# A change to a kernel

A Trainium2 kernel in raw Bass. Each change is traced through the code before it is run; then its result is given, and at the end why.

## The inputs

From the reference program:

~~~python
kernel_name = 'mk_adj_preln_d2_adj_r2_7d0e90'
~~~

The reference program's inputs, by name, type and shape:

~~~text
x: float32 [16, 512, 128]
adj: float32 [512, 512]
L0_gnn_alpha_train: float32 [512]
L0_gnn_w: float32 [128, 128]
L0_gnn_d: float32 [128]
L0_gnn_fc_in_w: float32 [128, 128]
L0_gnn_fc_in_b: float32 [128]
L1_gnn_Wc: float32 [128, 128]
L1_gnn_bc: float32 [128]
L1_gnn_g1: float32 [128]
L1_gnn_be1: float32 [128]
L1_gnn_Wq: float32 [128, 128]
L1_gnn_Wk: float32 [128, 128]
L1_gnn_Wv: float32 [128, 128]
L1_gnn_Wo: float32 [128, 128]
L1_gnn_bo: float32 [128]
L1_gnn_g2: float32 [128]
L1_gnn_be2: float32 [128]
L1_gnn_W1: float32 [128, 256]
L1_gnn_b1: float32 [256]
L1_gnn_W2: float32 [256, 128]
L1_gnn_b2: float32 [128]
L1_gnn_g3: float32 [128]
L1_gnn_be3: float32 [128]
~~~

## The kernel

This version passes the check below. Parts that the changes do not touch are left out, as marked.

~~~python
from contextlib import ExitStack
from math import comb
import concourse.bass as bass
from concourse import mybir
F32 = mybir.dt.float32
F32R = mybir.dt.float32r
BF16 = mybir.dt.bfloat16
ALU = mybir.AluOpType
ACT = mybir.ActivationFunctionType
AX = mybir.AxisListType
BATCH, N, D = 16, 512, 128
P = 128
NT = N // P
STEPS = 8
# ... lines 15 to 20 left out
GROUP = 3
# ... lines 22 to 31 left out
def rounds(eng, body, first_full, after_full, last, first=0):
# ... lines 33 to 43 left out
def two_layers(nc, x, adj, alpha, w, d, fc_w, fc_b, Wc, bc, g1, be1, Wq, Wk, Wv, Wo, bo, g2, be2, W1, b1, W2, b2,
# ... lines 45 to 47 left out
    with ExitStack() as whole:
        def tensor(ctx, name, shape, dt=F32):
            return ctx.enter_context(nc.sbuf_tensor(name, shape, dt))
        def sem(name):
            return whole.enter_context(nc.semaphore(name))
        psum = [whole.enter_context(nc.psum_tensor(f"bank{i}", [P, N], F32)) for i in range(8)]
        waited = (sem("dve_waited"), sem("pool_waited"))
        y = tensor(whole, "y", [P, BATCH * N])
        adjT = tensor(whole, "adjT", [P, NT, N])
        mask = tensor(whole, "mask", [P, NT, N], BF16)
        ident = tensor(whole, "ident", [P, P])
# ... lines 59 to 61 left out
        one = Shared()
        one.row_in = tensor(whole, "row_in", [1, ROWS, D])
        one.bc_all = tensor(whole, "bc_all", [P, ROWS, D])
        one.Wcs = tensor(whole, "W_c", [P, D])
        one.Wqs = tensor(whole, "W_q", [P, D])
        one.Wks = tensor(whole, "W_k", [P, D])
        one.Wvs = tensor(whole, "W_v", [P, D])
        one.Wos = tensor(whole, "W_o", [P, D])
        one.W1s = tensor(whole, "W1s", [P, HID])
        one.W2s = tensor(whole, "W2s", [P, HT, D])
        one.b1s = tensor(whole, "b1s", [P, HT])
        one.stats = tensor(whole, "stats_a", [P, NT, 6])
        one.mv = tensor(whole, "mv_a", [P, NT, 2])
        one.var_eps = tensor(whole, "ve_a", [P, NT])
        one.rstd = [tensor(whole, f"rstd_a{i}", [P, NT]) for i in range(2)]
        one.minus_one = tensor(whole, "minus_one", [P, NT])
        one.mean_rstd = tensor(whole, "mean_rstd_a", [P, NT])
        one.shift = [tensor(whole, f"shift_a{i}", [P, NT]) for i in range(2)]
        one.h = [tensor(whole, f"h{i}", [P, NT, D]) for i in range(2)]
        one.y, one.Lnorm, one.ident, one.exponent = y, adjT, ident, exponent
# ... lines 82 to 101 stand in the diff
        one.weights_loaded = sem("weights_loaded")
        one.mlp_loaded = sem("mlp_loaded")
        one.rows_spread = sem("rows_spread")
        one.rows_copied = sem("rows_copied")
        one.minus_set = sem("minus_set")
        one.stats_ready = sem("a_stats")
        one.mv_ready = sem("a_mv")
        one.pool_step = sem("a_pool")
        one.scales = sem("a_scales")
        one.h_ready = sem("h_ready")
        one.conv_psum, one.conv_ready, one.z_psum, one.z_ready = (
            sem(n) for n in ("conv_psum", "conv_ready", "z_psum", "z_ready"))
        one.b_stats_ready, one.b_mv_ready, one.b_pool = sem("b_stats"), sem("b_mv"), sem("b_pool")
        one.z_std_ready, one.z_gain_ready, one.z_norm_ready, one.x1_ready, one.x1_bo_ready = (
            sem(n) for n in ("z_std_ready", "z_gain_ready", "z_norm_ready", "x1_ready", "x1_bo_ready"))
        one.x1T_psum, one.x1T_ready = sem("x1T_psum"), sem("x1T_ready")
        one.q_psum, one.q_hi_ready, one.q_lo_ready = sem("q_psum"), sem("q_hi_ready"), sem("q_lo_ready")
        one.k_psum, one.k_hi_ready, one.k_lo_ready = sem("k_psum"), sem("k_hi_ready"), sem("k_lo_ready")
        one.v_psum, one.v_copied = sem("v_psum"), sem("v_copied")
        one.q_written, one.k_written = ([sem(f"{n}_written{i}") for i in range(2)] for n in "qk")
        one.stacked = [sem(f"stacked{i}") for i in range(2)]
        layer0(nc, whole, tensor, sem, psum, x_dram, adj, alpha, w, d, fc_w, fc_b,
               (bc, g1, be1, bo, g2, be2, b2, g3, be3), (Wc, Wq, Wk, Wv, Wo), (W1, W2, b1), one,
               y, adjT, mask, ident, ones, exponent, two_over_lam, waited)
        layer1(nc, whole, tensor, sem, psum, one, out_dram, y, adjT, mask, ident, ones, exponent, two_over_lam, waited)
def inverse_root(pool, b, mv, mv_ready, var_eps, rstd, pool_step, used_sem, used, exponent, pool_waited):
# ... lines 128 to 131 left out
    pool.tensor_scalar(var_eps[:, :], mv[:, :, 1], EPS, None, ALU.add).then_inc(pool_step, 1)
# ... lines 133 to 143 left out
def normalise(act, one, b, s, t):
# ... lines 145 to 147 left out
    act.activation(one.h[s][:, t, :], one.y[:, bass.ds(b * N + t * D, D)], ACT.Relu,
                   scale=one.rstd[s][:, t:t + 1], bias=one.shift[s][:, t:t + 1]).then_inc(one.h_ready, 1)
# ... lines 150 to 155 left out
    last = pe.matmul(bank[:, :], one.h[s][:, k, :], one.Lnorm[:, k, :], start=k == 0, stop=k == NT - 1)
    if k == NT - 1:
        last.then_inc(one.conv_psum, 1)
def conv_out(act, one, bank, b):
    act.wait_ge(one.conv_psum, b + 1)
    act.activation(one.convT[:, :], bank[:, :], ACT.Copy).then_inc(one.conv_ready, 1)
# ... lines 162 to 164 left out
        last = pe.matmul(bank[:, t * D:(t + 1) * D], one.convT[:, t * P:(t + 1) * P], one.Wcs[:, :],
                         start=True, stop=True)
    last.then_inc(one.z_psum, 1)
def z_out(dve, one, bank, b):
    dve.wait_ge(one.z_psum, b + 1)
    at_least(dve, one.z_std_ready, b)
    dve.tensor_tensor(out=one.z[:, :, :], in0=bank[:, :].rearrange("p (t d) -> p t d", d=D),
                      in1=all_tiles(one, BC), op=ALU.add).then_inc(one.z_ready, 1)
# ... lines 173 to 175 left out
        last = dve.bn_stats(stats[:, t, :], source(t))
# ... lines 177 to 181 left out
        last = dve.bn_aggr(mv[:, t, :], stats[:, t, :])
# ... lines 183 to 192 left out
        last = dve.tensor_scalar(out[:, t, :], source[:, t, :], mv[:, t, 0:1], rstd[:, t:t + 1],
                                 ALU.subtract, ALU.mult)
# ... lines 195 to 202 left out
def norm_z(pool, one, b):
# ... lines 204 to 208 left out
    pool.tensor_tensor(out=one.z_norm[:, :, :], in0=one.z_gain[:, :, :], in1=all_tiles(one, BE1),
                       op=ALU.add).then_inc(one.z_norm_ready, 1)
def residual(dve, one, b, s):
# ... lines 212 to 214 left out
    dve.scalar_tensor_tensor(out=flat(one.x1[s]), in0=flat(one.z_norm), scalar=0.0, in1=flat(one.h[s]),
                             op0=ALU.max, op1=ALU.add).then_inc(one.x1_ready, 1)
# ... lines 217 to 219 left out
        last = pe.transpose(bank[:, t * P:(t + 1) * P], one.x1[s][:, t, :], one.ident[:, :])
    last.then_inc(one.x1T_psum, 1)
def x1T_out(act, one, bank, b):
    act.wait_ge(one.x1T_psum, b + 1)
    at_least(act, one.v_psum, b)
    act.activation(one.x1T[:, :], bank[:, :], ACT.Copy).then_inc(one.x1T_ready, 1)
def k_product(pe, one, bank, b):
    pe.wait_ge(one.x1T_ready, b + 1)
    pe.matmul(bank[:, :], one.Wks[:, :], one.x1T[:, :], start=True, stop=True).then_inc(one.k_psum, 1)
def q_product(pe, one, bank, b):
    pe.matmul(bank[:, :], one.Wqs[:, :], one.x1T[:, :], start=True, stop=True).then_inc(one.q_psum, 1)
def v_product(pe, one, bank, b):
    for t in range(NT):
        last = pe.matmul(bank[:, t * D:(t + 1) * D], one.x1T[:, t * P:(t + 1) * P], one.Wvs[:, :],
                         start=True, stop=True)
    last.then_inc(one.v_psum, 1)
def k_hi_out(act, one, bank, b, s, half):
    act.wait_ge(one.k_psum, b + 1)
    if not (isinstance(b, int) and b == 0):
        act.wait_ge(one.k_written[1 - s], 16 * (half + s))
    act.activation(one.k_parts[:, 0, :], bank[:, :], ACT.Copy).then_inc(one.k_hi_ready, 1)
def q_hi_out(act, one, bank, b, s, half):
    act.wait_ge(one.q_psum, b + 1)
    if not (isinstance(b, int) and b == 0):
        act.wait_ge(one.q_written[1 - s], 16 * (half + s))
    act.activation(one.q_parts[:, 0, :], bank[:, :], ACT.Copy, scale=-float(HD) ** -0.5).then_inc(one.q_hi_ready, 1)
# ... lines 246 to 254 left out
def v_out(act, one, bank, b, s):
    act.wait_ge(one.v_psum, b + 1)
    act.activation(flat(one.v[s]), bank[:, :], ACT.Copy).then_inc(one.v_copied, 1)
# ... lines 258 to 269 left out
def layer0(nc, whole, tensor, sem, psum, x_dram, adj, alpha, w, d, fc_w, fc_b, rows, weights, mlp, one,
           y, adjT, mask, ident, ones, exponent, two_over_lam, waited):
    dve_waited, pool_waited = waited
    with ExitStack() as ctx:
        def sb(name, shape, dt=F32):
            return tensor(ctx, name, shape, dt)
# ... lines 276 to 279 left out
        P3T = sb("P3T", [P, NT, N])
        a_exp = sb("a_exp", [P, NT])
        a_one = sb("a_one", [P, NT])
        a_sig = sb("a_sig", [P, NT])
        edge_scale = sb("edge_scale", [P, NT])
# ... lines 285 to 299 stand in the diff
        diagonal = sb("diagonal", [P, NT, D], BF16)
        trace_part = sb("trace_part", [P, 1])
        trace = sb("trace", [P, 1])
# ... lines 303 to 312 left out
        x_in = [sb(f"x_in{i}", [P, NT, D]) for i in range(2)]
# ... lines 314 to 320 left out
        x_bias = sb("x_bias", [P, NT, D])
        x0_parts = [[sb(f"x0_{part}{i}", [P, NT, D], F32R) for part in ("hi", "lo")] for i in range(2)]
        T_parts = [[[sb(f"T{m}_{part}{i}", [P, N], F32R) for part in ("hi", "lo")] for m in range(GROUP)]
                   for i in range(2)]
        C2 = sb("C2", [P, NT, D])
        Y1 = sb("Y1", [P, NT, D])
        with ExitStack() as early:
            A, Pn, PT, P2T = (tensor(early, n, [P, NT, N]) for n in ("A", "Pn", "PT", "P2T"))
        PT_hi, P2T_hi, PT_lo, P2T_lo = (sb(n, [P, NT, N], F32R) for n in ("PT_hi", "P2T_hi", "PT_lo", "P2T_lo"))
# ... lines 330 to 349 left out
        P2_psum = sem("P2_psum")
# ... lines 351 to 353 left out
        U_psum = sem("U_psum")
        U_ready = sem("U_ready")
        beta_ready = sem("beta_ready")
        rows_psum = sem("rows_psum")
        rows_ready = sem("rows_ready")
        bias_psum = sem("bias_psum")
        bias_ready = sem("bias_ready")
# ... lines 361 to 378 left out
        T_psum = [sem(f"T{m}_psum") for m in range(GROUP)]
        T_hi_ready, T_lo_ready = ([sem(f"T{m}_{part}_ready") for m in range(GROUP)] for part in ("hi", "lo"))
        x0_hi_ready, x0_lo_ready = sem("x0_hi_ready"), sem("x0_lo_ready")
        PT_hi_ready, PT_lo_ready, B_hi_ready, B_lo_ready = (
            sem(n) for n in ("PT_hi_ready", "PT_lo_ready", "B_hi_ready", "B_lo_ready"))
        C_psum = sem("C_psum")
        C2_ready = sem("C2_ready")
        Y1_psum = sem("Y1_psum")
        Y1_ready = sem("Y1_ready")
# ... lines 388 to 401 left out
        def diagonal_of(tile):
            a = tile[:, :, 0:D]
            step = list(map(list, a.ap))
            step[1][0] += D
            return bass.AP(tensor=a.tensor, offset=a.offset, ap=step)
        with nc.Block() as block:
# ... lines 408 to 439 left out
            def _(pool):
                pool.memset(ident[:, :], 0.0).then_inc(consts_set, 1)
# ... lines 442 to 445 left out
                pool.affine_select(out=ident[:, :], in_=ident[:, :], compare_op=ALU.not_equal, fill=1.0, base=0,
                                   pattern=[[-1, P]], channel_multiplier=1).then_inc(ident_ready, 1)
                def scales(b, s):
# ... lines 449 to 451 left out
                    pool.tensor_scalar(var_eps[s][:, :], mv[s][:, :, 1], EPS, None, ALU.add).then_inc(ln_pool, 1)
# ... lines 453 to 463 left out
                def round_(r, s, half):
# ... lines 465 to 468 left out
                    if within(r, 0, BATCH - 2):
                        scales(r + 1, 1 - s)
                    if isinstance(r, int) and r == BATCH - 1:
# ... lines 472 to 480 stand in the diff
                z_root(pool, one, 1)
                norm_z(pool, one, 1)
                h_scales(pool, one, 2, 0)
            @block.tensor
            def _(pe):
                pe.wait_ge(ident_ready, 1)
                pe.wait_ge(loaded, 16 * NT)
                for mt in range(NT):
                    for nt in range(NT):
                        last = pe.transpose(psum[mt][:, nt * P:(nt + 1) * P], A[:, nt, mt * P:(mt + 1) * P],
                                            ident[:, :])
                    last.then_inc(adjT_psum, 1)
                pe.wait_ge(small_loaded, 16 * 5)
                pe.transpose(psum[4][:, 0:D], w_in[:, :], ident[:, :]).then_inc(wT_psum, 1)
# ... lines 495 to 497 left out
                for mt in range(NT):
                    pe.wait_ge(adjT_ready, mt + 1)
                    for nt in range(NT):
                        last = pe.transpose(psum[mt][:, nt * P:(nt + 1) * P], Pn[:, nt, mt * P:(mt + 1) * P],
                                            ident[:, :])
                    last.then_inc(PT_psum, 1)
                for k in range(1, STEPS + 1):
                    pe.wait_ge(power_ready, k)
                    pe.matmul(psum[5][:, 0:D + 1], W, powers[:, k - 1, :], start=True,
                              stop=True).then_inc(power_psum, 1)
                pe.wait_ge(PT_ready, NT)
                for mt in range(NT):
                    for k in range(NT):
                        last = pe.matmul(psum[mt][:, :], Pn[:, k, mt * P:(mt + 1) * P], PT[:, k, :],
# ... lines 512 to 514 left out
                pe.matmul(SQ_BANK[:, 0:1], ones[:, :], row_sum[:, :], start=True, stop=True).then_inc(sum_psum, 1)
                pe.wait_ge(power_ready, STEPS + 1)
                for k in range(STEPS + 1):
                    last = pe.matmul(FW(k), fc_in[:, :],
# ... lines 519 to 534 stand in the diff
                                         start=k == 0, stop=k == NT - 1)
                    last.then_inc(P3_psum, 1)
# ... lines 537 to 553 stand in the diff
                for c in range(3):
                    cols = min(N, ROWS * D - c * N)
                    pe.matmul(psum[1 + c][:, 0:cols], ones[0:1, :], row_flat[:, c * N:c * N + cols], start=True,
                              stop=True).then_inc(one.rows_spread, 1)
# ... lines 558 to 561 left out
                def square(q, s, mt, bank=SQ_BANK):
                    if mt == 0:
                        pe.wait_ge(trace_step, 3 * q + 1)
                    elif bank is SQ_BANK:
                        pe.wait_ge(square_ready, NT * q + mt)
                    for k in range(NT):
                        last = pe.matmul(bank[:, :], Sq[s][:, k, mt * P:(mt + 1) * P], Sq[s][:, k, :],
                                         start=k == 0, stop=k == NT - 1)
                    last.then_inc(square_psum, 1)
                def node_product(bank, s, power_parts):
                    for k in range(NT):
                        for n, (x, p) in enumerate(products(x0_parts[s], power_parts)):
                            last = pe.matmul(bank[:, :], x[:, k, :], p[:, k, :], start=k == 0 and n == 0,
                                             stop=k == NT - 1 and n == 2)
                    return last
                def early(r, at):
                    step = (r - (BATCH - 2), at) if isinstance(r, int) else None
                    if step == (0, 1):
                        pe.wait_ge(v_ready, 1)
                        for nt in range(NT):
                            for k in range(NT):
                                last = pe.matmul(SQ_BANK[:, nt:nt + 1], S[:, k, nt * P:(nt + 1) * P], v[:, k:k + 1],
                                                 start=k == 0, stop=k == NT - 1)
                        last.then_inc(Sv_psum, 1)
                    if step == (0, 2):
                        pe.wait_ge(Sv_step, 3)
                        pe.matmul(SQ_BANK[:, NT:NT + 2], ones[:, :], quotient[:, :], start=True,
                                  stop=True).then_inc(quotient_psum, 1)
                    if step == (1, 0):
                        pe.wait_ge(one.weights_loaded, 16 * 5)
                        pe.wait_ge(lam_step, 6 + NT)
                        for k in range(NT):
                            conv(pe, one, SQ_BANK, 0, 0, k)
                    if step == (1, 1):
                        conv_weights(pe, one, SQ_BANK, 0)
                    if step == (1, 3):
                        pe.wait_ge(one.z_ready, 1)
                        for k in range(NT):
                            conv(pe, one, SQ_BANK, 1, 1, k)
                    if step == (1, 4):
                        conv_weights(pe, one, SQ_BANK, 1)
                        x1_transpose(pe, one, psum[4], 0, 0)
                    if step == (2, 5):
                        k_product(pe, one, psum[5], 0)
                        q_product(pe, one, psum[6], 0)
                    if step == (2, 4):
                        v_product(pe, one, psum[4], 0)
                def round_(r, s, half):
                    enters, leaves, squares = within(r, 0, BATCH - 1), within(r, 1, BATCH), within(r, 0, BATCH - 3)
# ... lines 611 to 617 stand in the diff
                        for nt in range(NT):
                            at_least(pe, y_ready, NT * (r - 2) + nt + 1)
                            if nt == 1:
                                early(r, 5)
                            for m in range(GROUP):
                                for n, (t, b) in enumerate(products(T_parts[1 - s][m], B_parts)):
                                    last = pe.matmul(psum[nt][:, 0:GROUP * D], t[:, nt * P:(nt + 1) * P],
                                                     b[:, m, :, :].rearrange("p i d -> p (i d)"),
                                                     start=m == 0 and n == 0, stop=m == GROUP - 1 and n == 2,
                                                     skip_group_check=True)
                            last.then_inc(C_psum, 1)
                    if squares:
                        trace_sum(q)
                    early(r, 0)
                    if enters:
                        pe.wait_ge(x0_ready, r + 1)
                        at_least(pe, T_lo_ready[0], r)
                        for nt in range(NT):
                            last = pe.transpose(psum[4][:, nt * P:(nt + 1) * P], x0[:, nt, :], ident[:, :])
                        last.then_inc(T_psum[0], 1)
                        pe.wait_ge(x0_lo_ready, r + 1)
                        pe.wait_ge(PT_lo_ready, 1)
# ... lines 640 to 652 stand in the diff
                            for k in range(NT):
                                last = pe.matmul(psum[nt][:, D:2 * D], P3T[:, k, nt * P:(nt + 1) * P], C2[:, k, :],
                                                 start=False, stop=k == NT - 1, skip_group_check=True)
                            last.then_inc(Y1_psum, 1)
                    early(r, 2)
                    if squares:
                        square(q, qs, 1)
                    if first:
# ... lines 661 to 665 left out
                    early(r, 3)
                    if squares:
                        square(q, qs, 2)
                    if first:
                        bias_part()
                    if leaves:
                        pe.wait_ge(Y1_ready, NT * r)
                        for nt in range(NT):
                            for k in range(NT):
                                last = pe.matmul(psum[nt][:, 0:D], P3T[:, k, nt * P:(nt + 1) * P], Y1[:, k, :],
                                                 start=False, stop=k == NT - 1, skip_group_check=True)
                            last.then_inc(Y0_psum, 1)
                    early(r, 4)
                    if squares:
                        square(q, qs, 3)
                    if squares_again(r):
# ... lines 682 to 688 stand in the diff
                        pe.wait_ge(square_ready, NT * (q + 2))
                rounds(pe, round_, 2, BATCH - 2, BATCH + 1)
            @block.scalar
            def _(act):
                act.wait_ge(small_loaded, 16 * 5)
                act.activation(a_exp[:, :], alpha_in[:, :], ACT.Exp, scale=-1.0).then_inc(alpha_exp, 1)
                for mt in range(NT):
                    act.wait_ge(adjT_psum, mt + 1)
                    act.activation(adjT[:, mt, :], psum[mt][:, :], ACT.Copy).then_inc(adjT_ready, 1)
                for mt in range(NT):
                    act.wait_ge(PT_psum, mt + 1)
                    act.activation(PT[:, mt, :], psum[mt][:, :], ACT.Copy).then_inc(PT_ready, 1)
                for mt in range(NT):
                    act.wait_ge(P2_psum, mt + 1)
                    act.activation(P2T[:, mt, :], psum[mt][:, :], ACT.Copy).then_inc(P2_ready, 1)
                def enter(b, s):
# ... lines 705 to 708 left out
                    for t in range(NT):
                        last = act.activation(x0[:, t, :], x_in[s][:, t, :], ACT.Relu,
                                              scale=rstd[s][:, t:t + 1], bias=shift_ln[s][:, t:t + 1])
                    last.then_inc(x0_ready, 1)
                    act.wait_ge(x0_ready, b + 1)
                    act.activation(x0_parts[s][0][:, :, :], x0[:, :, :], ACT.Copy).then_inc(x0_hi_ready, 1)
                act.wait_ge(PT_ready, NT)
                act.wait_ge(S_ready, 3)
                act.activation(PT_parts[0][:, :, :], PT[:, :, :], ACT.Copy).then_inc(PT_hi_ready, 1)
                enter(0, 0)
                for mt in range(NT):
                    act.wait_ge(P3_psum, mt + 1)
                    act.activation(P3T[:, mt, :], psum[mt][:, :], ACT.Copy).then_inc(P3_ready, 1)
                act.wait_ge(P2_ready, NT)
                act.activation(P2T_parts[0][:, :, :], P2T[:, :, :], ACT.Copy).then_inc(PT_hi_ready, 1)
                def T_hi(m, b, s):
                    act.wait_ge(T_psum[m], b + 1)
                    act.activation(T_parts[s][m][0][:, :], psum[4 + m][:, :], ACT.Copy).then_inc(T_hi_ready[m], 1)
                def square_out(q, s, mt, bank=SQ_BANK):
# ... lines 728 to 730 left out
                    act.activation(Sq[1 - s][:, mt, :], bank[:, :], ACT.Copy,
                                   scale=trace_inv2[:, 0:1]).then_inc(square_ready, 1)
                def round_(r, s, half):
# ... lines 734 to 746 stand in the diff
                        T_hi(0, r, s)
# ... lines 748 to 757 stand in the diff
                    if squares:
                        square_out(q, qs, 1)
                    if within(r, 0, BATCH - 2):
# ... lines 761 to 763 left out
                    if last_rounds == 0:
                        for t in range(NT):
                            normalise(act, one, 1, 1, t)
                    if last_rounds == 1:
                        conv_out(act, one, SQ_BANK, 1)
                        x1T_out(act, one, psum[4], 0)
                    if last_rounds == 2:
# ... lines 771 to 779 left out
                act.wait_ge(B_step, STEPS + 1 + n_B)
                act.activation(B_parts[0][:, :, :, :], B[:, :, :, :], ACT.Copy).then_inc(B_hi_ready, 1)
                rounds(act, round_, 2, BATCH - 2, BATCH + 1)
            @block.vector
            def _(dve):
                dve.wait_ge(alpha_exp, 1)
                dve.tensor_scalar(a_one[:, :], a_exp[:, :], 1.0, None, ALU.add).then_inc(dve_setup, 1)
# ... lines 787 to 790 left out
                dve.tensor_scalar(self_scale[:, :], a_sig[:, :], -0.5 * DT, 1.0 - DT, ALU.mult,
                                  ALU.add).then_inc(dve_setup, 1)
# ... lines 793 to 798 left out
                for t in range(NT):
                    block_t = Pn[:, t, t * P:(t + 1) * P]
                    dve.wait_ge(P_ready, NT)
                    dve.scalar_tensor_tensor(out=block_t, in0=ident[:, :], scalar=self_scale[:, t:t + 1],
                                             in1=block_t, op0=ALU.mult, op1=ALU.add).then_inc(P_ready, 1)
# ... lines 804 to 815 left out
                dve.tensor_copy(powers[:, 1, D:D + 1], psum[5][:, D:D + 1]).then_inc(power_ready, 1)
                for k in range(2, STEPS + 1):
                    dve.wait_ge(power_psum, k)
                    dve.tensor_copy(powers[:, k, :], psum[5][:, 0:D + 1]).then_inc(power_ready, 1)
                dve.memset(U[:, :, 0:1], 1.0).then_inc(U_ready, 1)
                dve.wait_ge(power_ready, STEPS + 1)
# ... lines 822 to 825 left out
                dve.tensor_tensor(out=S[:, :, :], in0=A[:, :, :], in1=adjT[:, :, :], op=ALU.add).then_inc(S_ready, 1)
                dve.wait_ge(S_ready, 1)
                dve.tensor_reduce(row_sum[:, :], S[:, :, :].rearrange("p t n -> p (t n)"), AX.X,
                                  ALU.add).then_inc(S_ready, 1)
# ... lines 830 to 844 left out
                dve.tensor_reduce(U[:, :, 1], Pn[:, :, :], AX.X, ALU.add).then_inc(U_ready, 1)
# ... lines 846 to 848 left out
                for j in range(STEPS + 1):
# ... lines 850 to 852 left out
                    dve.tensor_scalar(B[:, j % GROUP, j // GROUP, :], FW(k),
                                      float(comb(STEPS, j)), None, ALU.mult).then_inc(B_step, 1)
                for i in range(STEPS):
                    for j in range(STEPS - i):
# ... lines 857 to 860 left out
                        dve.scalar_tensor_tensor(out=Bj, in0=powers[:, i, 0:D], scalar=DT * comb(i + j, j), in1=Bj,
                                                 op0=ALU.mult, op1=ALU.add).then_inc(B_step, 1)
                dve.wait_ge(sum_psum, 1)
                dve.tensor_scalar(shift[:, :], SQ_BANK[:, 0:1], 0.5 / N, TINY, ALU.mult,
                                  ALU.add).then_inc(S0_ready, 1)
# ... lines 866 to 869 left out
                for t in range(NT):
                    dve.scalar_tensor_tensor(out=Sq[0][:, t, t * P:(t + 1) * P], in0=ident[:, :],
                                             scalar=shift[:, 0:1], in1=S[:, t, t * P:(t + 1) * P],
                                             op0=ALU.mult, op1=ALU.add).then_inc(S0_ready, 1)
                dve.wait_ge(S0_ready, 3 + NT)
                dve.tensor_tensor_reduce(diagonal[:, :, :], diagonal_of(Sq[0]).bitcast(F32), ident_tiles, 1.0, 0.0, ALU.mult,
                                         ALU.add, trace_part[:, :]).then_inc(trace_part_ready, 1)
# ... lines 877 to 886 left out
                def early(r, at):
                    step = (r - (BATCH - 2), at) if isinstance(r, int) else None
                    if step == (0, 0):
                        for b in range(2):
                            y_moments(dve, one, b)
                        dve.tensor_reduce(v[:, :], Sq[0][:, :, :].bitcast(F32), AX.X, ALU.add).then_inc(v_ready, 1)
                    if step == (0, 1):
# ... lines 894 to 899 left out
                        dve.tensor_tensor_reduce(scratch4[:, :], v[:, :], v[:, :], 1.0, 0.0, ALU.mult, ALU.add,
                                                 quotient[:, 1:2]).then_inc(Sv_step, 1)
                    if step == (0, 2):
# ... lines 903 to 907 left out
                        dve.tensor_scalar(lam[:, :], quotient_all[:, 0:1], den_inv[:, 0:1], 1e-8, ALU.mult,
                                          ALU.add).then_inc(lam_step, 1)
# ... lines 910 to 917 left out
                        for t in range(NT):
                            own = adjT[:, t, t * P:(t + 1) * P]
                            dve.tensor_tensor(out=own, in0=own, in1=ident[:, :], op=ALU.subtract).then_inc(lam_step, 1)
                    if step == (1, 1):
                        z_out(dve, one, SQ_BANK, 0)
                        z_moments(dve, one, 0)
                    if step == (1, 3):
                        z_standard(dve, one, 0)
                    if step == (1, 4):
                        residual(dve, one, 0, 0)
# ... lines 928 to 934 stand in the diff
                        y_moments(dve, one, 2)
                def trace_out(q):
                    dve.wait_ge(trace_psum, q + 1)
# ... lines 938 to 944 left out
                def trace_parts(q, s):
                    dve.wait_ge(square_ready, NT * (q + 1))
                    dve.tensor_tensor_reduce(diagonal[:, :, :], diagonal_of(Sq[1 - s]).bitcast(F32), ident_tiles, 1.0,
                                             0.0, ALU.mult, ALU.add, trace_part[:, :]).then_inc(trace_part_ready, 1)
                def round_(r, s, half):
                    enters, leaves, squares = within(r, 0, BATCH - 1), within(r, 1, BATCH), within(r, 0, BATCH - 3)
                    q, qs = first_squaring(r, s)
# ... lines 952 to 964 stand in the diff
                    early(r, 2)
                    if enters:
                        T_lo(2, r, s)
                    early(r, 3)
# ... lines 969 to 972 left out
                    if leaves:
                        dve.wait_ge(x_bias_ready, r)
                        for nt in range(NT):
                            dve.wait_ge(Y0_psum, NT * (r - 1) + nt + 1)
                            dve.tensor_tensor(out=y[:, bass.ds((r - 1) * N + nt * D, D)], in0=psum[nt][:, 0:D],
                                              in1=x_bias[:, nt, :], op=ALU.add).then_inc(y_ready, 1)
                    early(r, 4)
                    if squares:
                        trace_parts(q, qs)
# ... lines 982 to 1004 stand in the diff
                    dve.tensor_tensor(out=parts[1][:, :, :], in0=whole_power[:, :, :],
# ... lines 1006 to 1012 stand in the diff
                    dve.tensor_copy(one.bc_all[:, :, :].rearrange("p r d -> p (r d)")[:, c * N:c * N + cols],
                                    psum[1 + c][:, 0:cols]).then_inc(one.rows_copied, 1)
                rounds(dve, round_, 2, BATCH - 2, BATCH + 1)
# ... lines 1016 to 1024 left out
TURNED = 8
# ... lines 1026 to 1029 left out
def layer1(nc, whole, tensor, sem, psum, one, out_dram, y, adjT, mask, ident, ones, exponent, two_over_lam, waited):
    dve_waited, pool_waited = waited
    x2 = tensor(whole, "x2", [P, BATCH * N])
    bc_all = one.bc_all
    Wos, W1s, W2s, b1s = one.Wos, one.W1s, one.W2s, one.b1s
    with ExitStack() as ctx:
        def sb(name, shape, dt=F32):
            return tensor(ctx, name, shape, dt)
# ... lines 1038 to 1040 left out
        one.x1[1], one.v[1] = sb("x1_1", [P, NT, D]), sb("v_1", [P, NT, D])
        x1 = one.x1
        x1_bo = [sb(f"x1_bo{i}", [P, NT, D]) for i in range(2)]
        one.q_stack[1], one.k_stack[1] = (sb(f"{n}_stack1", [P, HEADS, N], F32R) for n in "qk")
# ... lines 1045 to 1073 left out
        with nc.Block() as block:
# ... lines 1075 to 1078 left out
            def _(pool):
                def add_bo(b, s):
                    pool.wait_ge(x1_ready, b + 1)
                    at_least(pool, z2_ready, b - 1)
                    pool.tensor_tensor(out=x1_bo[s][:, :, :], in0=x1[s][:, :, :], in1=all_tiles(one, BO),
                                       op=ALU.add).then_inc(x1_bo_ready, 1)
                def round_(r, s, half):
                    enters, attends, leaves = parts(r)
# ... lines 1087 to 1108 left out
            def _(pe):
# ... lines 1110 to 1146 left out
                def round_(r, s, half):
                    enters, attends, leaves = parts(r)
# ... lines 1149 to 1199 left out
            def _(act):
                def copy_turned(batch, u):
                    act.wait_ge(turned_psum, UNITS * batch + u + 1)
                    act.activation(probT[u % TURNED][:, :, :].rearrange("p t n -> p (t n)"), psum[2 + u % 2][:, :],
                                   ACT.Copy).then_inc(copied_act, 1)
                def round_(r, s, half):
                    enters, attends, leaves = parts(r)
                    a, e = r - 1, r - 2
                    for u in range(UNITS):
                        if attends:
# ... lines 1210 to 1212 left out
                            act.activation(prob[u % RING][:, :], prob[u % RING][:, :], ACT.Exp,
                                           bias=low[:, u % TURNED:u % TURNED + 1], scale=-1.0,
# ... lines 1215 to 1231 left out
                        if u == AT_SPREAD_OUT and leaves:
                            act.wait_ge(spread_psum, e + 1)
                            at_least(act, oT_ready, e)
                            act.activation(spread[:, :], B_BANK[:, :], ACT.Copy).then_inc(spread_ready, 1)
# ... lines 1236 to 1239 left out
            def _(dve):
# ... lines 1241 to 1244 left out
                def round_(r, s, half):
                    enters, attends, leaves = parts(r)
                    a, e = r - 1, r - 2
                    for u in range(UNITS):
# ... lines 1249 to 1285 left out
                        if u == AT_Z2 and leaves:
# ... lines 1287 to 1289 left out
                            dve.tensor_tensor(out=flat(z2), in0=B_BANK[:, :], in1=flat(x1_bo[s]),
                                              op=ALU.add).then_inc(z2_ready, 1)
# ... lines 1292 to 1304 left out
    with ExitStack() as ctx:
        def sb(name, shape, dt=F32):
            return tensor(ctx, name, shape, dt)
# ... lines 1308 to 1325 left out
        with nc.Block() as block:
# ... lines 1327 to 1336 left out
            def _(pool):
                def tiles(t, b):
                    return t[:, bass.ds(b * N, N)].rearrange("p (t d) -> p t d", d=D)
                def round_(r, s, half):
                    if within(r, 0, BATCH - 1):
                        at_least(pool, z3_ready, r - 1)
                        pool.tensor_tensor(out=x2_b2[s][:, :, :], in0=tiles(x2, r), in1=all_tiles(one, B2),
                                           op=ALU.add).then_inc(x2_b2_ready, 1)
                    if within(r, 1, BATCH):
# ... lines 1346 to 1348 left out
                        pool.tensor_tensor(out=y_be3[1 - s][:, :, :], in0=tiles(y, b), in1=all_tiles(one, BE3),
                                           op=ALU.add).then_inc(y_be3_ready, 1)
# ... lines 1351 to 1354 left out
                def transpose(b, s):
                    pe.wait_ge(x2_now_ready, b + 1)
                    at_least(pe, x2T_ready, b - 1)
                    for t in range(NT):
                        last = pe.transpose(psum[s][:, t * P:(t + 1) * P], x2_now[s][:, t, :], ident[:, :])
                    last.then_inc(x2T_psum, 1)
# ... lines 1361 to 1381 left out
            def _(act):
                def fetch(b, s):
                    at_least(act, x2T_psum, b - 1)
                    act.activation(flat(x2_now[s]), x2[:, bass.ds(b * N, N)], ACT.Copy).then_inc(x2_now_ready, 1)
                def transposed_out(b, s):
                    act.wait_ge(x2T_psum, b + 1)
                    act.activation(x2T[s][:, :], psum[s][:, :], ACT.Copy).then_inc(x2T_ready, 1)
                def round_(r, s, half):
                    if within(r, 0, BATCH - 1):
                        for j in range(HT):
                            act.wait_ge(hid_psum, HT * r + j + 1)
                            act.activation(gelu[s][:, j, :], psum[2 + HT * s + j][:, :], ACT.Gelu,
                                           bias=b1s[:, j:j + 1]).then_inc(gelu_ready, 1)
# ... lines 1395 to 1403 left out
            def _(dve):
                def round_(r, s, half):
                    if within(r, 1, BATCH):
# ... lines 1407 to 1409 left out
                        dve.tensor_tensor(out=flat(z3[1 - s]), in0=psum[7 - s][:, :], in1=flat(x2_b2[1 - s]),
                                          op=ALU.add).then_inc(z3_ready, 1)
# ... lines 1412 to 1462 left out
~~~

## The check

Each version is built for the chip and then run in the instruction-level simulator with its race detector on. The run must end, and the outputs must be finite and agree with the reference within bounds. A version can fail by a data race, a semaphore race, a deadlock, NaN or inf, wrong values, a read of memory that it has not written, or a refusal by the build. The simulator fills memory that was never written with NaN and refuses most reads of bytes that still belong to an earlier tile.

## Change 1, to the kernel above

~~~diff
--- before.py
+++ after.py
@@ -82,20 +82,22 @@
         one.dve_waited, one.pool_waited = waited
         one.b_stats, one.b_mv = tensor(whole, "stats_b", [P, NT, 6]), tensor(whole, "mv_b", [P, NT, 2])
         one.b_var_eps, one.b_rstd = tensor(whole, "ve_b", [P, NT]), tensor(whole, "rstd_b", [P, NT])
-        one.convT = tensor(whole, "convT", [P, N])
-        one.z, one.z_std = (tensor(whole, n, [P, NT, D]) for n in ("z", "z_std"))
         one.v = [tensor(whole, "v_0", [P, NT, D]), None]
         with ExitStack() as early:
             one.S = tensor(early, "S", [P, NT, N])
             one.Sq = [tensor(early, f"Sq{i}", [P, NT, N], F32R) for i in range(2)]
             one.B = tensor(early, "B", [P, GROUP, GROUP, D])
+            one.powers = tensor(early, "powers", [P, STEPS + 1, D + 1])
+            one.U_rows = tensor(early, "U_rows", [GROUP, N])
             one.w_in, one.fc_in, one.wT, one.dwT = (tensor(early, n, [P, D]) for n in ("w_in", "fc_in", "wT", "dwT"))
         one.q_parts, one.k_parts = (tensor(whole, n, [P, 2, N], F32R) for n in ("q_parts", "k_parts"))
         one.q_stack, one.k_stack = [None, None], [None, None]
         one.q_stack[0], one.k_stack[0] = (tensor(whole, f"{n}_stack0", [P, HEADS, N], F32R) for n in "qk")
         one.x1 = [tensor(whole, "x1_0", [P, NT, D]), None]
         one.x1T = tensor(whole, "x1T", [P, N])
-        one.z_gain, one.z_norm = (tensor(whole, n, [P, NT, D]) for n in ("z_gain", "z_norm"))
+        one.convT = tensor(whole, "convT", [P, N])
+        one.z, one.z_std, one.z_gain, one.z_norm = (
+            tensor(whole, n, [P, NT, D]) for n in ("z", "z_std", "z_gain", "z_norm"))
         one.bounce = [[nc.dram_tensor(f"bounce_{n}{i}", (2, P, N), F32, kind="Internal").ap() for i in range(2)]
                       for n in "qk"]
         one.rows_loaded = sem("rows_loaded")
@@ -285,15 +287,15 @@
         self_scale = sb("self_scale", [P, NT])
         d_clip = sb("d_clip", [P, 1])
         d_dt = sb("d_dt", [P, 1])
-        powers = sb("powers", [P, STEPS + 1, D + 1])
+        powers = one.powers
         W = powers[:, 1, 0:D]
         B = one.B
         B_parts = [sb(f"B_{part}", [P, GROUP, GROUP, D], F32R) for part in ("hi", "lo")]
-        U = sb("U", [P, NT, STEPS + 1])
+        U = sb("U", [P, NT, GROUP])
         beta = sb("beta", [P, STEPS + 1])
-        U_rows = sb("U_rows", [STEPS + 1, N])
-        beta_rows = sb("beta_rows", [STEPS + 1, D])
-        bias = sb("bias", [P, NT, D])
+        U_rows = one.U_rows
+        beta_rows = sb("beta_rows", [GROUP, GROUP * D])
+        bias = sb("bias", [P, NT, GROUP, D])
         S, Sq = one.S, one.Sq
         row_sum = sb("row_sum", [P, 1])
         shift = sb("shift", [P, 1])
@@ -472,9 +474,9 @@
                         z_root(pool, one, 0)
                         norm_z(pool, one, 0)
                     b = r
-                    pool.wait_ge(bias_ready, 1)
+                    pool.wait_ge(bias_ready, NT)
                     at_least(pool, y_ready, NT * b)
-                    pool.tensor_tensor(out=x_bias[:, :, :], in0=x_in[s][:, :, :], in1=bias[:, :, :],
+                    pool.tensor_tensor(out=x_bias[:, :, :], in0=x_in[s][:, :, :], in1=bias[:, :, 0, :],
                                        op=ALU.add).then_inc(x_bias_ready, 1)
                 scales(0, 0)
                 rounds(pool, round_, 2, BATCH - 2, BATCH)
@@ -519,16 +521,12 @@
                                      powers[:, k, 0:D], start=True, stop=True)
                 last.then_inc(FW_psum, 1)
                 pe.wait_ge(P2_ready, NT)
-                def U_columns(g):
-                    op, first, n_cols = ((P2T, 0, 2), (P3T, 1, 3), (P3T, 4, 2))[g]
-                    pe.wait_ge(U_ready, g + 2)
-                    for nt in range(NT):
-                        for k in range(NT):
-                            last = pe.matmul(psum[6 if g == 0 else 0][:, 4 * nt:4 * nt + n_cols],
-                                             op[:, k, nt * P:(nt + 1) * P], U[:, k, first:first + n_cols],
-                                             start=k == 0, stop=k == NT - 1)
-                    last.then_inc(U_psum, 1)
-                U_columns(0)
+                pe.wait_ge(U_ready, 2)
+                for nt in range(NT):
+                    for k in range(NT):
+                        last = pe.matmul(psum[6][:, nt:nt + 1], PT[:, k, nt * P:(nt + 1) * P], U[:, k, 1:2],
+                                         start=k == 0, stop=k == NT - 1)
+                last.then_inc(U_psum, 1)
                 for mt in range(NT):
                     for k in range(NT):
                         last = pe.matmul(psum[mt][:, :], Pn[:, k, mt * P:(mt + 1) * P], P2T[:, k, :],
@@ -537,17 +535,19 @@
                 pe.wait_ge(P3_ready, NT)
                 def bias_rows():
                     pe.wait_ge(one.rows_copied, 3)
-                    pe.wait_ge(U_ready, GROUP + 2)
+                    pe.wait_ge(U_ready, GROUP)
                     pe.wait_ge(beta_ready, STEPS + 1)
                     for nt in range(NT):
-                        pe.transpose(psum[1][0:STEPS + 1, nt * P:(nt + 1) * P], U[:, nt, :], ident[:, :])
-                    pe.transpose(psum[2][0:STEPS + 1, 0:D], beta[:, :], ident[:, :]).then_inc(rows_psum, 1)
+                        pe.transpose(psum[1][0:GROUP, nt * P:(nt + 1) * P], U[:, nt, :], ident[:, :])
+                    for i in range(GROUP):
+                        last = pe.transpose(psum[2][0:GROUP, i * D:(i + 1) * D], beta[:, i * GROUP:(i + 1) * GROUP],
+                                            ident[:, :])
+                    last.then_inc(rows_psum, 1)
                 def bias_part():
                     pe.wait_ge(rows_ready, 2)
                     for nt in range(NT):
-                        last = pe.matmul(psum[3][:, nt * D:(nt + 1) * D], U_rows[:, nt * P:(nt + 1) * P],
-                                         beta_rows[:, :], start=True, stop=True)
-                    last.then_inc(bias_psum, 1)
+                        pe.matmul(psum[nt][:, 0:GROUP * D], U_rows[:, nt * P:(nt + 1) * P], beta_rows[:, :],
+                                  start=True, stop=True).then_inc(bias_psum, 1)
                 pe.wait_ge(B_step, STEPS + 1 + n_B)
                 pe.wait_ge(one.rows_loaded, 16 * ROWS)
                 row_flat = one.row_in[:, :, :].rearrange("o r d -> o (r d)")
@@ -611,7 +611,7 @@
                     q, qs = first_squaring(r, s)
                     if isinstance(r, int) and r == 1:
                         pe.wait_ge(B_lo_ready, 1)
-                        pe.wait_ge(bias_ready, 1)
+                        pe.wait_ge(bias_ready, NT)
                     if leaves:
                         for m in range(GROUP):
                             pe.wait_ge(T_lo_ready[m], r)
@@ -640,13 +640,9 @@
                         at_least(pe, T_lo_ready[1], r)
                         node_product(psum[5], s, PT_parts).then_inc(T_psum[1], 1)
                     first = isinstance(r, int) and r == 0
-                    if first:
-                        U_columns(1)
                     early(r, 1)
                     if squares:
                         square(q, qs, 0)
-                    if first:
-                        U_columns(2)
                     if leaves:
                         pe.wait_ge(C2_ready, NT * r)
                         for nt in range(NT):
@@ -682,7 +678,7 @@
                         trace_sum(q + 1)
                         for mt in range(NT):
                             if r == 0:
-                                pe.wait_ge(bias_ready, 1)
+                                pe.wait_ge(bias_ready, NT)
                             else:
                                 pe.wait_ge(y_ready, mt + 1)
                             square(q + 1, 1, mt, psum[mt])
@@ -734,13 +730,9 @@
                     enters, leaves, squares = within(r, 0, BATCH - 1), within(r, 1, BATCH), within(r, 0, BATCH - 3)
                     q, qs = first_squaring(r, s)
                     last_rounds = r - (BATCH - 2) if isinstance(r, int) else None
-                    if leaves:
-                        for nt in range(NT):
-                            act.wait_ge(C_psum, NT * (r - 1) + nt + 1)
-                            act.activation(C2[:, nt, :], psum[nt][:, 2 * D:3 * D], ACT.Copy).then_inc(C2_ready, 1)
-                            if nt == 0 and last_rounds == 2:
-                                k_hi_out(act, one, psum[5], 0, 0, 0)
-                                q_hi_out(act, one, psum[6], 0, 0, 0)
+                    if last_rounds == 2:
+                        k_hi_out(act, one, psum[5], 0, 0, 0)
+                        q_hi_out(act, one, psum[6], 0, 0, 0)
                     if last_rounds == 1:
                         conv_out(act, one, SQ_BANK, 0)
                     if enters:
@@ -748,10 +740,6 @@
                         T_hi(1, r, s)
                     if squares:
                         square_out(q, qs, 0)
-                    if leaves:
-                        for nt in range(NT):
-                            act.wait_ge(Y1_psum, NT * (r - 1) + nt + 1)
-                            act.activation(Y1[:, nt, :], psum[nt][:, D:2 * D], ACT.Copy).then_inc(Y1_ready, 1)
                     if last_rounds == 0:
                         for t in range(NT):
                             normalise(act, one, 0, 0, t)
@@ -928,7 +916,7 @@
                         z_out(dve, one, SQ_BANK, 1)
                         z_moments(dve, one, 1)
                         z_standard(dve, one, 1)
-                    if step == (2, 0):
+                    if step == (2, 5):
                         k_lo_out(dve, one, psum[5], 0)
                         q_lo_out(dve, one, psum[6], 0)
                     if step == (2, 4):
@@ -952,13 +940,23 @@
                     early(r, 0)
                     if squares:
                         trace_out(q)
+                    if leaves:
+                        for nt in range(NT):
+                            if nt == 1:
+                                early(r, 5)
+                            dve.wait_ge(C_psum, NT * (r - 1) + nt + 1)
+                            dve.tensor_tensor(out=C2[:, nt, :], in0=psum[nt][:, 2 * D:3 * D], in1=bias[:, nt, 2, :],
+                                              op=ALU.add).then_inc(C2_ready, 1)
                     if enters:
                         T_lo(0, r, s)
                         T_lo(1, r, s)
                     early(r, 1)
+                    if leaves:
+                        for nt in range(NT):
+                            dve.wait_ge(Y1_psum, NT * (r - 1) + nt + 1)
+                            dve.tensor_tensor(out=Y1[:, nt, :], in0=psum[nt][:, D:2 * D], in1=bias[:, nt, 1, :],
+                                              op=ALU.add).then_inc(Y1_ready, 1)
                     if isinstance(r, int) and r == 0:
-                        U_out(1)
-                        U_out(2)
                         bias_rows_out()
                     if within(r, 0, BATCH - 2):
                         x_moments(r + 1, 1 - s, half + s)
@@ -982,23 +980,20 @@
                     if squares_again(r):
                         trace_out(q + 1)
                         trace_parts(q + 1, 1)
-                def U_out(g):
-                    first, n_cols = ((2, 2), (4, 3), (7, 2))[g]
-                    bank = psum[6 if g == 0 else 0][:, 0:4 * NT]
-                    dve.wait_ge(U_psum, g + 1)
-                    dve.tensor_copy(U[:, :, first:first + n_cols],
-                                    bank.rearrange("p (t c) -> p t c", c=4)[:, :, 0:n_cols]
-                                    ).then_inc(U_ready, 1)
                 def bias_rows_out():
                     dve.wait_ge(rows_psum, 1)
-                    dve.tensor_copy(U_rows[:, :], psum[1][0:STEPS + 1, :]).then_inc(rows_ready, 1)
-                    dve.tensor_copy(beta_rows[:, :], psum[2][0:STEPS + 1, 0:D]).then_inc(rows_ready, 1)
+                    dve.tensor_copy(U_rows[:, :], psum[1][0:GROUP, :]).then_inc(rows_ready, 1)
+                    dve.tensor_copy(beta_rows[:, :], psum[2][0:GROUP, 0:GROUP * D]).then_inc(rows_ready, 1)
                 def bias_and_B_out():
                     dve.wait_ge(B_hi_ready, 1)
                     dve.tensor_tensor(out=B_parts[1][:, :, :, :], in0=B[:, :, :, :],
                                       in1=B_parts[0][:, :, :, :].bitcast(F32), op=ALU.subtract).then_inc(B_lo_ready, 1)
-                    dve.wait_ge(bias_psum, 1)
-                    dve.tensor_copy(bias[:, :, :].rearrange("p t d -> p (t d)"), psum[3][:, :]).then_inc(bias_ready, 1)
+                    for nt in range(NT):
+                        dve.wait_ge(bias_psum, nt + 1)
+                        dve.tensor_copy(bias[:, nt, :, :].rearrange("p i d -> p (i d)"), psum[nt][:, 0:GROUP * D]
+                                        ).then_inc(bias_ready, 1)
+                dve.wait_ge(U_psum, 1)
+                dve.tensor_copy(U[:, :, 2], psum[6][:, 0:NT]).then_inc(U_ready, 1)
                 for n, (whole_power, parts) in enumerate(((PT, PT_parts), (P2T, P2T_parts))):
                     dve.wait_ge(PT_hi_ready, n + 1)
                     dve.wait_ge((P2_psum, P3_psum)[n], NT)
@@ -1006,7 +1001,6 @@
                                       in1=parts[0][:, :, :].bitcast(F32), op=ALU.subtract).then_inc(PT_lo_ready, 1)
                     if n == 0:
                         x0_lo(0, 0)
-                        U_out(0)
                 for c in range(3):
                     cols = min(N, ROWS * D - c * N)
                     dve.wait_ge(one.rows_spread, c + 1)
~~~

### Trace

1. Hunks in order.
 - Allocation: `convT`, `z`, `z_std` move behind `x1T`; `powers` and `U_rows` join the `early` stack.
 - layer0 names: `powers` and `U_rows` become aliases; `U` is [P, NT, 3], `beta_rows` [3, 384], `bias` [P, NT, 3, D].
 - Pool: waits `bias_ready` NT and reads `bias[:, :, 0, :]`.
 - PE setup: one group of `PT` × `U[:, k, 1:2]` into `psum[6][:, 0:4]`, one `U_psum` increment.
 - PE bias: transposes into `psum[1]`/`psum[2]`, then bias products into `psum[0..3][:, 0:384]`, four `bias_psum` increments.
 - PE waits on `bias_ready` become NT; `U_columns(1)` and `(2)` go.
 - ACT loses the `C2` and `Y1` copies; `k_hi_out`/`q_hi_out` stand alone.
 - DVE: `k_lo_out`/`q_lo_out` move to step (2, 5); it gains `C2` and `Y1` adds; `U_out` goes and one `U` copy stands before the lo loop.

2. Algebra. `B[:, j % GROUP, j // GROUP, :]` places power j = 3i+m at (m, i), and P3T is applied twice, to C2 and then Y1. The bias is the sum over j of (P^j 1)·beta_j, which factors the same way: bias_i = sum over m of (P^m 1)·beta_{3i+m}. Transposing `beta[:, 3i:3i+3]` gives row m, columns iD..iD+D, equal to beta_{3i+m}. The product with `U_rows` [3, 128] gives [128, 384], matching `bias[:, nt, i, d]`. Index 2 joins C2, 1 joins Y1 and 0 joins x_bias. Values agree if U column 2 is P(P1).

3. U column 2. `PT` as stationary gives PT.T @ (P1) = P·(P1), the convention that `P2T` used before. Column 1 is the reduce of `Pn`. Counts: memset 1, reduce 2, copy 3. The product waits for 2 and `bias_rows` for GROUP = 3. The copy reads `psum[6][:, 0:NT]` as four values per partition into `U[:, :, 2]`, shape [P, 4]. Shapes match.

4. Is `PT` still intact then? `PT_hi, P2T_hi, PT_lo, P2T_lo` are allocated after the stack of `A, Pn, PT, P2T` closes, with equal 8192-byte sizes, so in order `PT_lo` falls on `PT`. The lo loop for n = 0 writes it after `PT_hi_ready` 1 and `P2_psum` NT, neither of which covers the new PE read, which comes after the P2 products. However, `dve.wait_ge(U_psum, 1)` now stands before the loop, and `last.then_inc(U_psum, 1)` is on the last of those matmuls; the Trainium skill's TensorE page says matmuls complete in program order. PT_lo is written after the read. `PT_hi` falls on `A`.

5. Does that earlier DVE wait form a cycle? The PE group needs `P2_ready` NT (ACT copies, placed before its hi work) and `U_ready` 2, set by DVE earlier. FW needs `power_ready` 9, also earlier on DVE. Nothing there needs the lo parts. No cycle.

6. Bank 6 reuse. T2 goes to psum[6] in round 0. The visible `if first:` before left-out lines 661 to 665 is the natural place of `bias_rows`, which waits `U_ready` 3; independently, PE has waited `x0_lo_ready` 1, issued by DVE after the U copy. The copy is done first.

7. Banks 0 to 3 in round 0. Bank 0 last held P3, and PE waited `P3_ready` NT. Banks 1 and 2 are read by `bias_rows_out`, and `bias_part` waits `rows_ready` 2. Bank 3 held spread rows; `rows_copied` 3 was waited. DVE reads bank nt after `bias_psum` nt+1 while PE writes the next bank, so there is no collision. The squares on `psum[mt]` in round 0 wait `bias_ready` NT = 4, and four copies increment it. Round 1's C products wait for it too.

8. DVE reads its own `bias` in round 1. The Trainium skill warns that the DRAIN does not make a same-engine read-after-write safe. The read follows `C_psum` 1, whose matmuls came after PE's `bias_ready` NT wait, so the chain runs DVE → PE → DVE. Closed by a semaphore chain.

9. C2/Y1 counts. At r = 1 DVE waits C_psum 1..4 and makes C2_ready 4; PE waits NT·1. At r = 8: waits 29..32, total 32. At r = 16: 61..64, total 64. Y1 is identical. The C2 overwrite at r follows the C products of r, which PE issues after the Y1 products of r-1 that read C2. Each add has one PSUM input and one SBUF input, fp32, legal for DVE.

10. Cycle in a middle round, r = 8. PE: C, trace_sum, T0, T1, square 0, Y1 products, square 1, T2, square 2, Y0, square 3. DVE: trace_out, C2, T_lo(0), T_lo(1), Y1, x_moments, T_lo(2), x0_lo(r+1), Y0, trace_parts. C precedes trace_sum on PE, so C2 is never stuck. Y1 products need C2 and square 0's `trace_step`, both earlier on DVE. `x_moments(r+1)` now waits behind Y1, yet PE reaches Y1 with this round's x0 only; ACT's next enter comes after square_out 1, which PE reaches without moments. No cycle.

11. Tail rounds. r = 14: `early(r, 1)` on DVE needs Sv from PE, issued after T1; Y1 then follows, and PE's quotient product comes after its Y1 products. r = 15: z_out needs conv_weights, which PE issues at (1, 1) before Y1. r = 16: DVE takes C2[0], then k_lo/q_lo, needing ACT's hi copies, which need k_psum/q_psum from PE's `early(r, 5)` after bank 0. x1T came in round 15. C2[1] follows. Banks 5 and 6 are free by `T_lo_ready` 16. The order is live.

12. What did ACT's removed waits protect? `T_hi` writes `T_parts[s]`, last read by C in round r-1; T_psum r+1 covers that. x0_parts writes are covered by T_psum waits of the previous round and this one. `k_parts` over `S` (last read by PE at r = 14) follows k_psum. Nothing printed leans on the lost waits.

13. Aliasing of the moved tensors. Early stack: S and Sq 24576, B to 29184, powers (4644) to about 33828, `U_rows` (2048) to about 35.9k, four 512s to about 37.9k. HEADS is not printed; with 4, x1T ends at 28672, then convT, z, z_std, z_gain, z_norm to 38912, over B's tail, powers, U_rows and the weights. powers, `U_rows` and B are last read in setup or round 0; convT and z are first written in round 15. ACT's convT follows conv_psum 1, behind PE's `B_lo_ready` wait and its own bias products. DVE's z and z_std follow z_psum and `bias_psum`. Pool's z_gain/z_norm follow z_std_ready. With more heads these tensors would lie further out and alias less.

14. Space: that region was 6144 outside plus 32768, and is again 38912. layer0 drops powers 4644 and U_rows 2048, and gains bias 4096 and beta_rows 1024: a net fall. Layer1 sees the same total.

15. Weighing. No fault was found. The riskiest access is the new PE read of `PT` against the in-place `PT_lo` write, closed by `dve.wait_ge(U_psum, 1)` ahead of the lo loop; next is the aliasing of convT, z and z_std over powers and U_rows, closed by the round-15 semaphores. Left-out lines keep a little doubt. The forecast is a pass.

Verdict before the run: it passes the check (chance of passing: 88 in 100).

### Result

The version passed the check.

## Why change 1 passed

A near version failed with a data race:

~~~text
RaceCondition: Single-core race (core 0)
WRITE(PT_lo) without proper synchronization with prior op READ(PT) which is PE instruction #69, but this WRITE is only synchronized with PE instructions through #68.
Prior Instruction I-395 :  PE Matmult wait:S[U_ready]>=2 out=[dt.float32@bank6_set:[[512, 128], [1, 1]]] in=[dt.float32@U_set+1:[[12, 128], [1, 1]], dt.float32@PT_set:[[2048, 128], [1, 128]]] start_tensor_calc=True stop_tensor_calc=False tile_size=(128, 128) tile_position=(0, 0) 
[cut]
~~~

From that version to this one:

~~~diff
--- before.py
+++ after.py
@@ -993,4 +993,6 @@
                         dve.tensor_copy(bias[:, nt, :, :].rearrange("p i d -> p (i d)"), psum[nt][:, 0:GROUP * D]
                                         ).then_inc(bias_ready, 1)
+                dve.wait_ge(U_psum, 1)
+                dve.tensor_copy(U[:, :, 2], psum[6][:, 0:NT]).then_inc(U_ready, 1)
                 for n, (whole_power, parts) in enumerate(((PT, PT_parts), (P2T, P2T_parts))):
                     dve.wait_ge(PT_hi_ready, n + 1)
@@ -1000,6 +1002,4 @@
                     if n == 0:
                         x0_lo(0, 0)
-                        dve.wait_ge(U_psum, 1)
-                        dve.tensor_copy(U[:, :, 2], psum[6][:, 0:NT]).then_inc(U_ready, 1)
                 for c in range(3):
                     cols = min(N, ROWS * D - c * N)
~~~

Change 1 makes PE read `PT` later than before: after the P2 products it multiplies `PT[:, k, nt * P:(nt + 1) * P]` by `U[:, k, 1:2]` into `psum[6]`. `PT_lo` is allocated after the `early` stack holding `A, Pn, PT, P2T` closes. Four equal tensors replace four, so `PT_lo` takes the bytes of `PT`. DVE's lo loop overwrites them at n = 0, and its own waits there, `PT_hi_ready` 1 and `P2_psum` NT, end before the new read.

The order is kept by `dve.wait_ge(U_psum, 1)` ahead of the loop. The increment sits on the last matmul of the group, and the Trainium skill's TensorE page says matmuls complete in program order, so all the reads of `PT` are over.

The near version had the same wait after `x0_lo(0, 0)`, behind the n = 0 write. Its message names that pair: `WRITE(PT_lo)` against `READ(PT)`, a matmul with `wait:S[U_ready]>=2` and output in bank6, PE instruction #69, while the write was synchronized only through #68. The `P2_psum` wait does not reach that far: PE issues the sum product and the nine FW products between the P2 products and this group. #68 likely comes from a DVE wait on `FW_psum`, which the last FW product increments; that wait is not printed. The deciding rule, an overwrite of bytes that another engine reads needs a wait that covers the last such read, comes from the code's allocation and the message.

The trace in hindsight. The forecast was right, and step 4 decided it: it placed `PT_lo` on `PT`, saw that `PT_hi_ready` and `P2_psum` miss the new read, and named the wait that covers it. The near run confirms exactly that pair. Recounted: `C_psum` 29..32 at r = 8 and 61..64 at r = 16; `early` ends at 37952 bytes; the region is 38912 before and after with four heads. Step 13 rests on a guess of `HEADS`, and step 6 partly on left-out lines, though its `x0_lo_ready` argument stands alone. The pass settles, for the simulator, the doubts over aliasing, the tail rounds and the lost ACT waits; a chip run is not run.

To carry over. When a change adds a read of a buffer whose bytes a later tensor reuses, find the first write under the new name and check that the writer's waits, placed before that write, cover the last added read.
